# A change to a kernel

A Trainium2 kernel in raw Bass for eight cores. Each change is traced through the code before it is run; then its result is given, and at the end why.

## The inputs

From the reference program:

~~~python
kernel_name = 'mk_seq_preln_d1_jaxref_1024_4bc10d'
def setup_inputs(seed: int = 0):
    np.random.seed(seed)
    _w = jnp.asarray
    def _L0_attn_setup():
        import jax, jax.numpy as jnp
        import numpy as np
        B, T, C = (2, 2048, 1024)
        H, HS = (16, 64)
        key = jax.random.key(seed)
        k1, k2, k3, k4 = jax.random.split(key, 4)
        x = jax.random.normal(k1, (B, T, C), dtype=jnp.float32)
        w_qkv = jax.random.normal(k2, (H, 3 * HS, C), dtype=jnp.float32) * C ** (-0.5)
        w_proj = jax.random.normal(k3, (C, C), dtype=jnp.float32) * C ** (-0.5)
        b_proj = jax.random.normal(k4, (C,), dtype=jnp.float32) * 0.01
        return {'x': x, 'w_qkv': w_qkv, 'w_proj': w_proj, 'b_proj': b_proj}
    _L0_attn_in = _L0_attn_setup()
    def _L0_ffn_setup():
        import jax, jax.numpy as jnp
        import numpy as np
        D_IN, D_HID = (1024, 4096)
        def _ternary(key, shape):
            return jax.random.randint(key, shape, -1, 2).astype(jnp.float32)
        def _tlin(x, w, s):
            return jnp.einsum('bsi,oi->bso', x, w) * s
        key = jax.random.key(seed)
        ks = jax.random.split(key, 12)
        inv = lambda fan: 1.0 / np.sqrt(fan).astype(np.float32)
        return {'x': jax.random.normal(ks[0], (4, 2048, D_IN), dtype=jnp.float32), 'w1_w': _ternary(ks[1], (D_HID, D_IN)), 'w1_s': jax.random.uniform(ks[2], (D_HID,), dtype=jnp.float32) * inv(D_IN), 'w2_w': _ternary(ks[3], (D_HID, D_IN)), 'w2_s': jax.random.uniform(ks[4], (D_HID,), dtype=jnp.float32) * inv(D_IN), 'h1_w': _ternary(ks[5], (D_HID, D_HID)), 'h1_s': jax.random.uniform(ks[6], (D_HID,), dtype=jnp.float32) * inv(D_HID), 'h2_w': _ternary(ks[7], (D_HID, D_HID)), 'h2_s': jax.random.uniform(ks[8], (D_HID,), dtype=jnp.float32) * inv(D_HID), 'w3_w': _ternary(ks[9], (D_IN, D_HID)), 'w3_s': jax.random.uniform(ks[10], (D_IN,), dtype=jnp.float32) * inv(D_HID)}
    _L0_ffn_in = _L0_ffn_setup()
    _d = {
        "L0_attn_x": _L0_attn_in["x"],
        "L0_attn_w_qkv": _L0_attn_in["w_qkv"],
        "L0_attn_w_proj": _L0_attn_in["w_proj"],
        "L0_attn_b_proj": _L0_attn_in["b_proj"],
        "L0_ffn_w1_w": _L0_ffn_in["w1_w"],
        "L0_ffn_w1_s": _L0_ffn_in["w1_s"],
        "L0_ffn_w2_w": _L0_ffn_in["w2_w"],
        "L0_ffn_w2_s": _L0_ffn_in["w2_s"],
        "L0_ffn_h1_w": _L0_ffn_in["h1_w"],
        "L0_ffn_h1_s": _L0_ffn_in["h1_s"],
        "L0_ffn_h2_w": _L0_ffn_in["h2_w"],
        "L0_ffn_h2_s": _L0_ffn_in["h2_s"],
        "L0_ffn_w3_w": _L0_ffn_in["w3_w"],
        "L0_ffn_w3_s": _L0_ffn_in["w3_s"],
    }
    _x0 = _d["L0_attn_x"]
    _d["L0_attn_x"] = jax.random.normal(jax.random.fold_in(jax.random.key(seed), 1), (16, 2048, 1024), dtype=_x0.dtype)
    del _x0
    return _d
~~~

## The kernel

This version passes the check below. Parts that the changes do not touch are left out, as marked.

~~~python
from contextlib import ExitStack
import numpy as np
import concourse.bass as bass
import concourse.mybir as mybir
from concourse.bass_utils import run_bass_kernel_spmd
F32 = mybir.dt.float32
BF16 = mybir.dt.bfloat16
AF = mybir.ActivationFunctionType
ALU = mybir.AluOpType
AX = mybir.AxisListType
def real_cfg():
    return dict(B=2, T=2048, C=1024, H=16, DH=4096, SW=1024)
class Plan:
    def __init__(self, B, T, NHP, NTC, dist):
        NQT, self.NQC = T // 128, T // 512
# ... lines 16 to 46 stand in the diff
                for tt in range(NQC):
                    self.fill += [("q", g + 2, tt), ("k", g + 2, tt)]
            if g // 2 + 1 < G // 2:
# ... lines 50 to 56 stand in the diff
                for i in tiles:
                    lns += [("ln", 1, i), ("la", 1, i)]
            late = []
            tiles = dist(g)
            if tiles:
                late = [("pl", i) for i in tiles[:2]] + [None] * (20 if len(tiles) == 1 else 4)
                for i in tiles:
                    late += [("pb", i)] + [("pj", i, c) for c in range(4)]
                    if i + 2 in tiles:
                        late.append(("pl", i + 2))
                    late += [("pa", i)]
            items = [x for qc in range(NQC) for x in self.main(qc)]
            self.weave(g, items, [side, lns, late])
        while self.late:
            self.value(self.late.pop(0))
        for item in self.norms:
# ... lines 73 to 79 stand in the diff
            self.number[e] = n
            if kind in ("s1", "nt", "tr") or (kind == "pj" and e[2] == 0):
                k = 0 if ended[0] <= ended[1] else 1
                self.slot[e], self.before[e] = k, holder[k]
                holder[k] = e
                ended[k] = len(self.events) if kind == "pj" else at
# ... lines 86 to 93 stand in the diff
        self.events.append(event)
        if kind in ("q", "k", "v") and event[3] == 1:
            self.events.append((kind + "e",) + event[1:3])
        if kind == "nt":
            self.events.append(("nr",) + event[1:])
        if kind == "tr":
            self.events.append(("te", event[1]))
        if kind == "pj" and event[2] == 3:
            self.events.append(("res", event[1]))
    def main(self, qc):
        return [(qc, h, kt) for h in range(2) for kt in range(4 * qc + 4)]
    def qk(self, g, tt):
        return [(kind, g, tt, c) for kind in ("q", "k") for c in range(2)]
    def v(self, vg, tp):
        return [("v", vg, tp, c) for c in range(2)]
    def first_pass(self, g, qc):
        out = [("s1", g, qt, kc) for qt in range(4 * qc, 4 * qc + 4) for kc in range(qc + 1)]
        return out + [("nm", g, qc)]
    def pass_of(self, g):
        parts = [self.first_pass(g, qc) for qc in range(self.NQC)]
# ... lines 114 to 120 stand in the diff
                out.append(("ld", 0, i + 4))
# ... lines 122 to 132 stand in the diff
        pieces = []
        given = 0
        for n, (qc, h, kt) in enumerate(items):
            self.add("s2", g, qc, h, kt)
            self.late.append((g, qc, h, kt))
            for k, stream in enumerate(streams):
                upto = (n + 1) * len(stream) // len(items)
                for item in stream[done[k]:upto]:
                    if item:
                        self.add(*item)
                    if self.norms:
                        self.add(*self.norms.pop(0))
                done[k] = upto
            if pieces:
                self.add(*pieces.pop(0))
            elif given < (n + 1) * spare // len(items) and self.fill:
                unit = self.fill.pop(0)
                given += 1
                self.add(*unit, 0)
                pieces.append(unit + (1,))
            if len(self.late) > 3:
                last = self.value(self.late.pop(0))
                if last:
                    while pieces:
                        self.add(*pieces.pop(0))
                    if self.fill:
                        unit = self.fill.pop(0)
                        self.add(*unit, 0)
                        self.add(*unit, 1)
        while pieces:
            self.add(*pieces.pop(0))
        while self.fill:
            unit = self.fill.pop(0)
            self.add(*unit, 0)
            self.add(*unit, 1)
    def value(self, item):
        g, qc, h, kt = item
        self.add("av", g, qc, h, kt)
        if kt < 4 * qc + 3:
            return False
        while self.norms:
            self.add(*self.norms.pop(0))
        self.add("n0", g, qc, h)
        self.norms += [("n2", g, qc, h)] + [("n3", g, qc)] * h
        return True
def build(cfg):
    B, T, C, H, DH, SW = (cfg[k] for k in ("B", "T", "C", "H", "DH", "SW"))
    NCC, NQT, NQC, NHP, TOK, ND = C // 128, T // 128, T // 512, H // 2, B * T, DH // 128
    G, NSW = B * NHP, TOK // SW
    NTC, TH = SW // 128, SW // 512
# ... lines 183 to 192 left out
    plan = Plan(B, T, NHP, NTC, dist)
    num = plan.number
# ... lines 195 to 197 left out
        return dt(name, shape, F32, kind="ExternalInput").ap()
    x_in = inp("x", [TOK, C])
    wqk_in = inp("wqkT", [NHP, 128, NCC * 256])
    wv_in = inp("wvT", [NHP // 2, 128, NCC * 256])
# ... lines 202 to 209 left out
    ident_in = inp("ident", [128, 128])
    mask_in = inp("mask", [128, 128])
# ... lines 212 to 228 left out
    ident, mask = sb("ident_s", 128), sb("mask_s", 128)
# ... lines 230 to 244 left out
    QA = [sb(f"QA{k}", T) for k in range(3)]
    QB = [sb("QB0", T)]
    wqk = [sb(f"wqk{k}", NCC * 256) for k in range(2)]
    wv = [sb(f"wv{k}", NCC * 256) for k in range(2)]
    QB += [sb(f"QB{k}", T) for k in range(1, 3)]
    KA, KB = ([sb(f"{n}{k}", T) for k in range(3)] for n in ("KA", "KB"))
    Vb = [sb(f"V{k}", NQT * 2 * 192) for k in range(2)]
    Pt = [sb(f"Pt{k}", 512) for k in range(8)]
    nmz = [sb(f"nmz{k}", 512) for k in range(2)]
# ... lines 254 to 274 left out
    sums.append(sb("sums2", 512, F32))
# ... lines 276 to 297 left out
    spair = st.enter_context(nc.psum_tensor("spair", [128, 1024], F32)).ap()
    opair = st.enter_context(nc.psum_tensor("opair", [128, 1024], F32)).ap()
    sps = [spair[:, :512], spair[:, 512:]]
# ... lines 301 to 308 stand in the diff
    s_xa = [sem(f"xa_loaded{k}") for k in range(4)]
    s_st, s_mv = sem("ln_stats"), sem("ln_mean_var")
    s_ve, s_rs, s_ap = sem("ln_var_eps"), sem("ln_rstd"), sem("ln_applied")
    s_xt = [sem(f"xnT_written{k}") for k in range(2)]
    s_tr, s_te = sem("xn_transposed"), sem("xnT_copied")
    s_q, s_k, s_v = sem("q_chunk"), sem("k_chunk"), sem("v_pair")
    s_qe, s_ke, s_ve2 = sem("q_copied"), sem("k_copied"), sem("v_copied")
    s_s1, s_mx, s_nm = sem("scores1"), sem("part_max"), sem("row_max")
    s_nt, s_nr = sem("max_rows"), sem("max_rows_copied")
    s_s2, s_ex, s_av, s_o = sem("scores2"), sem("exp_done"), sem("value_step"), sem("value_done")
    s_n0 = sem("o_copied")
    s_n1, s_rc, s_n2, s_n3 = sem("l_transposed"), sem("l_recip"), sem("r_transposed"), sem("o_normalised")
    s_ot = [sem(f"oT_stored{k}") for k in range(4)]
    s_xb, s_bb = [sem(f"xb_loaded{k}") for k in range(2)], sem("xb_biased")
    s_ol, s_wp = [sem(f"oT_loaded{k}") for k in range(3)], sem("wproj_cast")
    s_xb2 = [sem(f"xb_late_loaded{k}") for k in range(3)]
    s_pj, s_x1 = sem("proj_tile"), sem("x1_ready")
    s_x1s = [sem(f"x1_stored{k}") for k in range(2)]
    s_xs = [sem(f"xn2_stored{k}") for k in range(2)]
    s_x1p = [sem(f"x1_late_stored{k}") for k in range(2)]
    s_xsp = [sem(f"xn2_late_stored{k}") for k in range(2)]
    s_xt2 = [sem(f"xln2_written{k}") for k in range(2)]
    s_wf = [sem(f"wf_loaded{k}") for k in range(3)]
    s_ga, s_gb, s_si, s_hm = sem("w1_group"), sem("w2_group"), sem("silu_done"), sem("h_done")
    s_g, s_ge = sem("h12_group"), sem("h12_gelu")
    s_y, s_ye, s_yt = sem("w3_group"), sem("y_done"), sem("y_transposed")
    s_x2l = [sem(f"x2_loaded{k}") for k in range(2)]
    s_x2, s_out = sem("x2_ready"), sem("out_stored")
    s_ws, s_wss = sem("weight_sums"), sem("weight_sums_stored")
    s_wh = [[sem(f"wf_half_loaded{k}{j}") for j in range(2)] for k in range(3)]
    s_sa, s_sb, s_sc = sem("sum_b11_b22"), sem("sum_b11_b12"), sem("diff_b12_b22")
    s_sd, s_se = sem("diff_b21_b11"), sem("sum_b21_b22")
    s_m, s_pc, s_pa = sem("product"), sem("product_copied"), sem("product_added")
    def psum_free(t, event):
        before = plan.before[event]
        if before is None:
            return
        kind = before[0]
        if kind == "s1":
            t.wait_ge(s_mx, num[before])
        elif kind == "nt":
            t.wait_ge(s_nr, 2 * num["nr", before[1], before[2]])
        elif kind == "tr":
            t.wait_ge(s_te, before[1] + 1)
        elif kind == "pj":
            t.wait_ge(s_x1, before[1] + 1)
        elif kind == "q":
            t.wait_ge(s_qe, 2 * num["qe", before[1], before[2]])
        elif kind == "k":
# ... lines 358 to 363 stand in the diff
        if b == 0:
            t.wait_ge(s_te, last + 1)
            return
        n = (b - 1) * NQT + last + 1
# ... lines 368 to 379 stand in the diff
        for n in range(0, ND, 4):
            casts.append(("w12", w12B[n:n + 4].rearrange("a p n -> (a p) n"),
                          w12_in[n:n + 4].rearrange("a p n -> (a p) n")))
        for name, to, of, count in (("h1", h1B, h1_in, ND), ("h2", h2B, h2_in, ND), ("w3", w3B, w3_in, NCC)):
            for n in range(0, count, 2):
                casts.append((name, to[n:n + 2].rearrange("a p n -> (a p) n"),
                              of[n:n + 2].rearrange("a p n -> (a p) n")))
        early = len(casts)
        started = -1
        given = 0
# ... lines 390 to 400 stand in the diff
            elif e[0] == "ve" and e[2] == 0 and 1 <= e[1] < G // 2 - 1:
                to = e[1] + 1
                p.wait_ge(s_v, num["ve", to - 2, NQT // 2 - 1])
                p.dma_start(out=wv[to % 2], in_=wv_in[to % (NHP // 2)]).then_inc(s_wv[to % 2], 16)
            elif e[0] == "zero":
                set_zero(p, e[1])
            if e[0] == "s2" and e[1] > 0 and e[3:] in ((0, 0), (1, 0)) and e[2] >= NQC - 2:
                part = 2 * (e[2] - NQC + 2) + e[3] + 1
                upto = (4 * (e[1] - 1) + part) * early // (4 * (G - 1))
                if upto > given:
                    p.wait_ge(s_ex, num[e] - 4)
                for name, to, of in casts[given:upto]:
                    p.dma_start(out=to, in_=of, max_dma_last_dim=8192).then_inc(s_cw[name], 16)
# ... lines 414 to 419 stand in the diff
                if n < NQT + 2:
                    p.wait_ge(s_tr, NQT)
                else:
                    p.wait_ge(s_xt[n % 2], 16 * ((n - NQT) // 2))
# ... lines 424 to 430 left out
        for oc in range(ND):
            for q in tiles_after(oc):
# ... lines 433 to 436 left out
                p.wait_ge(s_ap, B * NQT + q + 1)
# ... lines 438 to 444 left out
    def sum_e(p, s, layer, c):
        src = hT if layer == 0 else gT
# ... lines 447 to 451 left out
        else:
            p.wait_ge(s_m, 7 * NH * n - 1)
            p.wait_ge(s_ge, (s * 2 * ND) * TH + 4 * (4 * c + 4))
# ... lines 455 to 467 stand in the diff
            p.wait_ge(s_xb[q % 2], 16 * (q // 2 + 1))
        else:
            p.wait_ge(s_xb2[(q - NA) % 3], 16 * ((q - NA) // 3 + 1))
        p.tensor_tensor(out=xb(q), in0=xb(q), in1=bbc, op=ALU.add).then_inc(s_bb, 1)
    def normalise_row(p, q):
        n = B * NQT + q
        ln_scale(p, n)
        p.wait_ge(s_rs, n + 1)
        if q < 2:
            p.wait_ge(s_xt[q % 2], 16 * ((B - 1) * NQT // 2))
# ... lines 478 to 484 left out
    def ln_scale(p, n):
        p.wait_ge(s_mv, n + 1)
        p.tensor_scalar(out=vare[n % 2], in0=mv[n % 4][:, 1:2], scalar1=1e-5, scalar2=None,
                        op0=ALU.add).then_inc(s_ve, 1)
# ... lines 489 to 492 left out
    def ln_apply(eng, n, src, dst):
        eng.tensor_scalar(out=dst, in0=src, scalar1=mv[n % 4][:, 0:1], scalar2=rstd[n % 2],
                          op0=ALU.subtract, op1=ALU.mult).then_inc(s_ap, 1)
    def scale_out(p, event):
        g, qc = event[1:]
        u = g * NQC + qc
        p.wait_ge(s_n2, num["n2", g, qc, 1])
        p.wait_ge(s_n0, num["n0", g, qc, 1])
# ... lines 501 to 503 left out
    def sync_program(e):
        started = False
        for ev in plan.events:
            if ev[0] == "ld":
                n = ev[1] * NQT + ev[2]
# ... lines 509 to 511 left out
            elif ev[0] == "ln" and not started:
                started = True
                for dst, src in ((identf, ident_in), (w1sv, w1s), (w2sv, w2s), (h1sv, h1s), (h2sv, h2s),
                                 (w3sv, w3s), (bbc, bproj_bc)):
                    e.dma_start(out=dst, in_=src).then_inc(s_constf, 16)
# ... lines 517 to 522 left out
            elif ev[0] == "n3":
                g, qc = ev[1:3]
                u = g * NQC + qc
                e.wait_ge(s_n3, num[ev])
                e.dma_start(out=oT_hbm[g % NHP][:, g // NHP * T + qc * 512: g // NHP * T + qc * 512 + 512],
                            in_=oT[u % 4]).then_inc(s_ot[u % 4], 16)
            elif ev[0] == "pl":
                q = ev[1]
                if q == 0:
                    e.wait_ge(s_ap, B * NQT)
                    for k in range(4):
                        e.wait_ge(s_ot[k], 16 * ((G - NHP) * NQC // 4))
                load_tile(e, q)
            elif ev[0] == "pa":
                q = ev[1]
                store_x1(e, q)
                e.wait_ge(s_ap, B * NQT + q + 1)
                if q == 0:
                    e.wait_ge(s_v, num["ve", (G - NHP) // 2 - 1, NQT // 2 - 1])
                    e.wait_ge(s_k, num["ke", G - NHP - 1, NQC - 1])
# ... lines 543 to 548 left out
        e.wait_ge(s_k, plan.total["ke"])
        e.wait_ge(s_v, plan.total["ve"])
        for s in range(NSW):
            for n in range(W12N):
                if s == 0 and n == 0:
                    e.wait_ge(s_cw["w12"], 16 * (ND // 4))
                if s == 0 and n == 2:
                    e.wait_ge(s_av, plan.total["av"])
# ... lines 557 to 566 left out
                if s == 0 and n == 2:
                    for k in range(4):
                        e.wait_ge(s_ot[k], 16 * (G * NQC // 4))
# ... lines 570 to 577 left out
            for layer, (name, src) in enumerate((("h1", h1B), ("h2", h2B))):
                if s == 0:
                    e.wait_ge(s_cw[name], 16 * (ND // 2))
                for oc in range(ND):
# ... lines 582 to 589 left out
                    e.dma_start(out=wf[nw % 3][:, :ND * 128], in_=src[order(oc)]).then_inc(s_wf[nw % 3], 16)
# ... lines 591 to 647 left out
    def load_xln2(e, s):
# ... lines 649 to 657 left out
        for i in range(NTC):
            q = s * NTC + i
            e.dma_start(out=xln2.rearrange("p (cc x) -> p cc x", x=SW)[:, :, i * 128:(i + 1) * 128],
# ... lines 661 to 683 left out
    def proj_qk(t, kind, g, tt, c):
        b = g // NHP
        if c == 0:
            t.wait_ge(s_wqk[g % 2], 16 * (g // 2 + 1))
            ln_ready(t, b, 4 * tt + 3)
# ... lines 689 to 695 stand in the diff
            m.then_inc(s_q if kind == "q" else s_k, 1)
    def proj_v(t, vg, tp, c):
        b = vg * 2 // NHP
        tok = 2 * tp + c
        if c == 0:
            t.wait_ge(s_wv[vg % 2], 16 * (vg // 2 + 1))
# ... lines 702 to 708 stand in the diff
            m.then_inc(s_v, 1)
    def turn_rows(t, event):
        i = event[1]
        t.wait_ge(s_ap, i + 1)
        psum_free(t, event)
        to = slot(event).bitcast(BF16)
        for cc in range(NCC):
            m = t.transpose(to[:, cc * 128:(cc + 1) * 128], xn[i % 2][:, cc * 128:(cc + 1) * 128], ident)
        m.then_inc(s_tr, 1)
    def scores1(t, event):
        g, qt, kc = event[1:]
        k3 = g % 3
        diag = kc == qt // 4
        w = (qt % 4 + 1) * 128 if diag else 512
        t.wait_ge(s_qe, 2 * num["qe", g, qt // 4])
        t.wait_ge(s_ke, 2 * num["ke", g, qt // 4])
        psum_free(t, event)
        pair = ((QB[k3][64:128], KB[k3][64:128]), (QA[k3][0:64], KA[k3][0:64]))
        for i, (q, k) in enumerate(pair):
# ... lines 728 to 733 stand in the diff
        m.then_inc(s_s1, 1)
    def max_rows(t, event):
        g, qc = event[1:]
        t.wait_ge(s_nm, num["nm", g, qc])
        psum_free(t, event)
        z = nmz[num[event] % 2]
        for j in range(4):
            m = t.matmul(slot(event)[:, j * 128:(j + 1) * 128], z[:, j * 128:(j + 1) * 128], ident,
                         start=True, stop=True)
        m.then_inc(s_nt, 1)
    def scores2(t, event):
        g, qc, h, kt = event[1:]
        n = num[event]
        if kt == 0 and h == 0:
# ... lines 748 to 753 stand in the diff
        m = t.matmul(sps[n % 2][:, :512 - off], k[g % 3][:, kt * 128:(kt + 1) * 128],
                     q[g % 3][:, qc * 512 + off: qc * 512 + 512], start=True, stop=not diag)
        if diag:
            m = t.matmul(sps[n % 2][:, :128], mask, ident, start=False, stop=True)
        m.then_inc(s_s2, 1)
    def values(t, event):
        g, qc, h, kt = event[1:]
        n = num["s2", g, qc, h, kt]
        last = kt == 4 * qc + 3
        off = max(0, kt - 4 * qc) * 128
        if kt == 0:
            if g * NQC + qc > 0:
                before = (g, qc - 1) if qc > 0 else (g - 1, NQC - 1)
                emptied = num["n0", g, qc, 0] if h == 1 else num[("n0",) + before + (1,)]
                t.wait_ge(s_n0, emptied)
                t.wait_ge(s_n1, emptied)
            elif h == 1:
# ... lines 771 to 777 stand in the diff
        m = t.matmul(ops[:, off:512], v, Pt[n % 8][:, :512 - off], start=(kt == 0), stop=last)
        m.then_inc(s_av, 1)
    def proj_piece(t, to, q, c):
        oh, half = c // 2, c % 2
        for cc in range(half * (NCC // 2), (half + 1) * (NCC // 2)):
            m = t.matmul(to[:, oh * 512:(oh + 1) * 512], oTl[q % 3][:, cc * 128:(cc + 1) * 128],
                         wprojS[:, cc * C + oh * 512: cc * C + oh * 512 + 512],
                         start=(cc == 0), stop=(cc == NCC - 1))
# ... lines 786 to 801 left out
    def order(i):
        return i // 2 + i % 2 * NH
    def part_of(src, k, n, d, count=1):
        return src.rearrange("p (d x) -> p d x", x=SW)[:, k * NH + d: k * NH + d + count, n * 512:(n + 1) * 512]
    def sum_of(kind, d, count=1):
        if kind == "a":
            where, d = high, d
        elif kind == "b":
# ... lines 810 to 815 left out
    def strassen_product(t, s, layer, pair, k, w):
        i = PRODUCTS[k]
        src = hT if layer == 0 else gT
# ... lines 819 to 828 left out
        for d in range(NH):
# ... lines 830 to 839 left out
            x = (part_of(src, 1, 1, d) if i == 5 else part_of(src, 0, 0, d) if i == 2 else
                 part_of(src, 0, 1, d) if i == 3 else part_of(src, 1, 0, d) if i == 4 else
                 sum_of({1: "a", 6: "b", 7: "e"}[i], d))
            m = t.matmul(bank(i), w[:, d * 128:(d + 1) * 128], x[:, 0],
                         start=(d == 0), stop=(d == NH - 1))
        m.then_inc(s_m, 1)
# ... lines 846 to 852 stand in the diff
            elif e[0] == "v":
                proj_v(t, *e[1:])
            elif e[0] == "tr":
# ... lines 856 to 858 left out
            elif e[0] == "nt":
                max_rows(t, e)
            elif e[0] == "s2":
# ... lines 862 to 864 left out
            elif e[0] == "pj":
                q, c = e[1:]
                if c == 0:
# ... lines 868 to 870 left out
                    psum_free(t, e)
                proj_piece(t, slot(("pj", q, 0)), q, c)
        t.wait_ge(s_mx, plan.total["s1"])
        t.wait_ge(s_nr, 2 * plan.total["nr"])
        t.wait_ge(s_x1, NA)
        nw, full, halves = 0, [0, 0, 0], [[0, 0], [0, 0], [0, 0]]
        for s in range(NSW):
            for n in range(W12N):
                full[nw % 3] += 1
                t.wait_ge(s_wf[nw % 3], 16 * full[nw % 3])
                for o in range(2):
                    oc = 2 * n + o
                    u = s * ND + oc
                    for th in range(TH):
# ... lines 885 to 887 left out
                        for part in range(2):
                            if u > 0:
                                if part == 0:
# ... lines 891 to 895 left out
                            for cc in range(NCC):
                                w = o * 2 * NCC * 128 + part * NCC * 128 + cc * 128
                                m = t.matmul(fb(2 * part + th), wf[nw % 3][:, w:w + 128],
                                             xln2[:, cc * SW + th * 512: cc * SW + th * 512 + 512],
                                             start=(cc == 0), stop=(cc == NCC - 1))
                            m.then_inc(s_ga if part == 0 else s_gb, 1)
                    if s == 0:
                        for q in tiles_after(oc):
                            t.wait_ge(s_ol[q % 3], 16 * (q // 3 + 1))
                            if q == NA:
                                t.wait_ge(s_ex, plan.total["s2"])
# ... lines 907 to 913 left out
            for layer in range(2):
                src = hT if layer == 0 else gT
# ... lines 916 to 924 left out
                for oc in range(ND):
# ... lines 926 to 933 left out
                    for th in range(TH):
                        if oc >= 2:
                            t.wait_ge(s_ge, (u - 2) * TH + th + 1)
                        for dc in range(ND):
                            m = t.matmul(fb((oc % 2) * 2 + th), wf[nw % 3][:, dc * 128:(dc + 1) * 128],
                                         src[:, dc * SW + th * 512: dc * SW + th * 512 + 512],
# ... lines 940 to 965 left out
    def ln_stats(v, n, src):
        for k in range(NST):
            m = v.bn_stats(stats[n % 2][:, k * 6:(k + 1) * 6], src[:, k * 512:(k + 1) * 512])
# ... lines 969 to 973 left out
    def part_max(v, event):
        g, qt, kc = event[1:]
        qc, j = qt // 4, qt % 4
        w = (j + 1) * 128 if kc == qc else 512
        pm = pmax[(g * NQC + qc) % 2]
        v.wait_ge(s_s1, num[event])
        src = slot(event).rearrange("p (h x) -> p h x", x=512)[:, :, :w]
        v.tensor_reduce(out=pm.rearrange("p (j h k) -> p j h k", h=2, k=4)[:, j, :, kc:kc + 1], in_=src,
                        axis=AX.X, op=ALU.max, negate=True).then_inc(s_mx, 1)
    def row_max(v, event):
        g, qc = event[1:]
# ... lines 985 to 990 stand in the diff
        with nc.allow_low_precision(reason="the row maximum only shifts the exponent"):
            v.tensor_reduce(out=z.unsqueeze(3), in_=pm, axis=AX.X, op=ALU.min, negate=False).then_inc(s_nm, 1)
    def normalise(v, event):
        step, g, qc, h = event
        n = num[event]
        lo, ro = (64, 0) if h == 0 else (0, 64)
        l, o = slice(lo, lo + 64), slice(ro, ro + 64)
        u = g * NQC + qc
        if step == "n0":
            v.wait_ge(s_av, num["av", g, qc, h, 4 * qc + 3])
            v.transpose(lt[o], ops[l]).then_inc(s_n1, 1)
        else:
            v.wait_ge(s_n1, n)
            v.reciprocal(rc[o], lt[o].rearrange("p (j x) -> p j x", x=32)[:, :, 0]).then_inc(s_rc, 1)
            v.wait_ge(s_rc, n)
# ... lines 1006 to 1018 stand in the diff
                v.wait_ge(s_xa[n % 4], 16 * (n // 4 + 1))
                ln_stats(v, n, xa[n % 4])
            elif e[0] == "la" and e[1] == 0:
                n = e[2]
                v.wait_ge(s_rs, n + 1)
# ... lines 1024 to 1031 stand in the diff
                row_max(v, e)
            elif e[0] in ("n0", "n2"):
                normalise(v, e)
            elif e[0] == "res":
                residual(v, e[1], slot(("pj", e[1], 0)))
        for s in range(NSW):
            for oc in range(ND):
                for th in range(TH):
                    n = (s * ND + oc) * TH + th
                    if n == 0 or n == (ND - 4) * TH:
                        v.wait_ge(s_n3, G * NQC)
                        for k in range(4):
                            v.wait_ge(s_ot[k], 16 * (G * NQC // 4))
# ... lines 1045 to 1087 left out
    def sum_a(v, s, layer, c):
        src, n = (hT, gT)[layer], (s - 1) * 2 + layer
# ... lines 1090 to 1096 left out
        v.tensor_tensor(out=sum_of("a", 4 * c, 4), in0=part_of(src, 0, 0, 4 * c, 4), in1=part_of(src, 1, 1, 4 * c, 4),
                        op=ALU.add).then_inc(s_sa, 1)
    def sum_b(v, s, layer, c):
        src, n = (hT, gT)[layer], (s - 1) * 2 + layer
# ... lines 1101 to 1105 left out
        v.tensor_tensor(out=sum_of("b", 4 * c, 4), in0=part_of(src, 0, 0, 4 * c, 4), in1=part_of(src, 0, 1, 4 * c, 4),
                        op=ALU.add).then_inc(s_sb, 1)
    def diff_c(v, s, layer, c):
        src, n = (hT, gT)[layer], (s - 1) * 2 + layer
        v.wait_ge(s_sb, n * CH + c + 1)
        v.tensor_tensor(out=part_of(src, 0, 1, 4 * c, 4), in0=part_of(src, 0, 1, 4 * c, 4),
                        in1=part_of(src, 1, 1, 4 * c, 4), op=ALU.subtract).then_inc(s_sc, 1)
    def diff_d(v, s, layer, c):
        src, n = (hT, gT)[layer], (s - 1) * 2 + layer
        sum_e(v, s, layer, c)
        v.wait_ge(s_se, n * CH + c + 1)
        v.tensor_tensor(out=part_of(src, 1, 0, 4 * c, 4), in0=part_of(src, 1, 0, 4 * c, 4),
                        in1=part_of(src, 0, 0, 4 * c, 4), op=ALU.subtract).then_inc(s_sd, 1)
# ... lines 1119 to 1153 left out
    def add_product3(v, pairs):
        v.wait_ge(s_pc, 3 * pairs + 2)
        v.tensor_tensor(out=sums[2], in0=bank(5), in1=sums[2], op=ALU.add).then_inc(s_pa, 1)
        v.wait_ge(s_pa, 8 * pairs + 2)
        v.tensor_tensor(out=sums[0], in0=bank(3), in1=sums[0], op=ALU.add).then_inc(s_pa, 1)
    def add_product6(v, pairs):
        v.wait_ge(s_m, 7 * pairs + 5)
        v.wait_ge(s_pa, 8 * pairs + 4)
        v.tensor_tensor(out=sums[0], in0=bank(6), in1=sums[0], op=ALU.add).then_inc(s_pa, 1)
    def add_product7(v, pairs):
        v.wait_ge(s_m, 7 * pairs + 6)
        v.tensor_tensor(out=sums[1], in0=bank(7), in1=sums[1], op=ALU.add).then_inc(s_pa, 1)
    def add_product4(v, pairs):
        v.wait_ge(s_pc, 3 * pairs + 3)
        v.wait_ge(s_pa, 8 * pairs + 6)
        v.tensor_tensor(out=sums[1], in0=sums[2], in1=sums[1], op=ALU.add).then_inc(s_pa, 1)
        v.tensor_tensor(out=sums[2], in0=bank(2), in1=sums[2], op=ALU.add).then_inc(s_pa, 1)
    def final_add(v, f):
# ... lines 1172 to 1175 left out
        v.tensor_tensor(out=cols, in0=(spair if f % 2 == 0 else opair).rearrange("p (i c) -> p i c", c=128)[:, :NTC],
                        in1=cols, op=ALU.add).then_inc(s_x2, 1)
    def residual(v, q, src):
# ... lines 1179 to 1182 left out
        elif q >= NA + 2:
            v.wait_ge(s_x1p[q % 2], 16 * ((q - NA) // 2))
        if q >= 2:
            v.wait_ge(s_ap, B * NQT + q - 1)
# ... lines 1187 to 1192 stand in the diff
                g, tt = e[1:]
                a.wait_ge(s_q, num[e])
# ... lines 1195 to 1210 stand in the diff
                a.copy(xnT[0].rearrange("p (cc x) -> p cc x", x=T)[:, :, i * 128:(i + 1) * 128],
# ... lines 1212 to 1218 stand in the diff
                    a.wait_ge(s_av, num["av", 2 * vg - 3, NQC - 1, 1, NQT - 1])
                a.copy(dst, src).then_inc(s_ve2, 1)
            elif e[0] == "nr":
# ... lines 1222 to 1227 stand in the diff
                g, qc, h = e[1:]
                o = slice(64 * h, 64 * h + 64)
                u = g * NQC + qc
                a.wait_ge(s_av, num["av", g, qc, h, 4 * qc + 3])
                if u >= 2 and h == 0:
                    a.wait_ge(s_n3, u - 1)
                a.copy(oc_[u % 2][o], ops[o]).then_inc(s_n0, 1)
            elif e[0] == "s2":
                g, qc, h, kt = e[1:]
                n = num[e]
                w = 512 - max(0, kt - 4 * qc) * 128
# ... lines 1239 to 1241 left out
                a.activation(out=Pt[n % 8][:, :w], in_=sps[n % 2][:, :w], func=AF.Exp).then_inc(s_ex, 1)
        a.wait_ge(s_constf, 16 * 7)
        a.wait_ge(s_av, plan.total["av"])
        for s in range(NSW):
# ... lines 1246 to 1253 left out
            for layer in range(2):
                dst, scale = (gT, h1sv) if layer == 0 else (hT, h2sv)
                for pair in range(NH if s > 0 else 0):
# ... lines 1257 to 1263 left out
                    a.copy(sums[0], bank(1)).then_inc(s_pc, 1)
                    a.wait_ge(s_m, 7 * pairs + 4)
                    a.wait_ge(s_ge, gelus)
                    a.copy(sums[2], bank(3)).then_inc(s_pc, 1)
                    for added, of, half, th in ((3, 2, 0, 1), (5, 0, 1, 1), (7, 1, 0, 0), (8, 2, 1, 0)):
                        if added == 7:
                            a.wait_ge(s_m, 7 * pairs + 7)
                            a.wait_ge(s_ge, gelus + 1)
                            a.copy(sums[2], bank(4)).then_inc(s_pc, 1)
# ... lines 1273 to 1278 left out
                for i in range(ND):
                    oc = order(i)
                    for th in range(TH):
                        n = (layer * ND + i) * TH + th
                        a.wait_ge(s_g, n + 1)
                        if n == 0:
                            a.wait_ge(s_ap, B * NQT + NT)
# ... lines 1286 to 1306 left out
def make_inputs(cfg, full_inputs):
    B, T, C, H, DH = (cfg[k] for k in ("B", "T", "C", "H", "DH"))
    NCC, NHP, ND = C // 128, H // 2, DH // 128
# ... lines 1310 to 1318 left out
    ident = np.eye(128, dtype=np.float32)
    wqkv = f32("L0_attn_w_qkv").reshape(NHP, 2, 3, 64, NCC, 128)
    wqk = wqkv[:, :, 0:2].transpose(0, 5, 4, 2, 1, 3)
    wv = wqkv[:, :, 2].reshape(NHP // 2, 2, 2, 64, NCC, 128).transpose(0, 5, 4, 1, 2, 3)
    wproj = f32("L0_attn_w_proj").reshape(C, NCC, 128).transpose(2, 1, 0)
    w12 = np.concatenate([blocks(f32("L0_ffn_w1_w")), blocks(f32("L0_ffn_w2_w"))], axis=2)
    common = dict(
        ident=ident, mask=np.triu(np.ones((128, 128), dtype=np.float32), k=1) * -1.0e9,
# ... lines 1327 to 1340 left out
def kernel(L0_attn_x, L0_attn_w_qkv, L0_attn_w_proj, L0_attn_b_proj,
# ... lines 1342 to 1358 left out
    B, T, C = cfg["B"], cfg["T"], cfg["C"]
    outs = [r["out"].reshape(B, T, C) for r in res.results]
    return np.concatenate(outs, axis=0)
~~~

## The check

Each version is built for the chip and then run in the instruction-level simulator with its race detector on. The run must end, and the outputs must be finite and agree with the reference within bounds. A version can fail by a data race, a semaphore race, a deadlock, NaN or inf, wrong values, a read of memory that it has not written, or a refusal by the build. The simulator fills memory that was never written with NaN and refuses most reads of bytes that still belong to an earlier tile.

## Change 1, to the kernel above

~~~diff
--- before.py
+++ after.py
@@ -16,31 +16,16 @@
         NQC = self.NQC
         G = B * NHP
         self.events, self.late, self.norms, self.fill = [], [], [], []
-        for i in range(4):
-            self.add("ld", 0, i)
-        for item in self.prepare(0, NQT):
-            self.add(*item)
-        second = self.pass_of(1)
-        for qc in range(NQC):
-            side = []
-            if qc + 1 < NQC:
-                side += self.prepare(qc + 1, NQT)
-            if qc == NQC - 1:
-                for c in range(1, NQC):
-                    side += self.qk(1, c) + second[c]
-                for c in range(NQC):
-                    side += self.qk(2, c)
-                for tp in range(NQT // 4):
-                    side += self.v(1, tp)
-            elif qc == NQC - 2:
-                side += self.qk(1, 0) + second[0]
-            self.weave(0, self.main(qc), [side])
-        for g in range(1, G):
+        self.opening(NQT)
+        for g in range(G):
             side, lns = [], []
+            if g == 0:
+                side = self.first_pass(0, NQC - 1)
+                side.insert(4, ("nt", 0, NQC - 2))
             if g + 1 < G:
                 for part in self.pass_of(g + 1):
                     side += part
-                side.insert(4, ("nt", g, NQC - 1))
+                side.insert(4 if g else 4 * NQC + 6, ("nt", g, NQC - 1))
             else:
                 side = [None] * 4 + [("nt", g, NQC - 1)] + [None] * 40
             if g + 2 < G:
@@ -50,7 +35,7 @@
                 half = NQT // 4
                 for tp in range(half * (g % 2), half * (g % 2) + half):
                     self.fill.insert(3 * (tp % half) + 2, ("v", g // 2 + 1, tp))
-            if g < NHP - 1 and B > 1:
+            if 0 < g < NHP - 1 and B > 1:
                 each = -(-NQT // (NHP - 3))
                 tiles = range((g - 1) * each, min(g * each, NQT))
                 lns = [("ld", 1, i) for i in tiles]
@@ -73,7 +58,8 @@
             self.add(*item)
         self.number, self.slot, self.before = {}, {}, {}
         last = {}
-        holder, ended = [None, None, None], [0, 0]
+        holder, ended = [None] * 5, [0, 0]
+        units, second = 0, False
         for at, e in enumerate(self.events):
             kind = e[0]
             n = last[kind] = last.get(kind, 0) + 1
@@ -86,8 +72,14 @@
             elif kind == "res":
                 ended[self.slot["pj", e[1], 0]] = at
             elif kind in ("q", "k", "v") and e[3] == 0:
-                self.before[e] = holder[2]
-                holder[2] = e
+                k = 0 if second else units % 3
+                units += 1
+                self.slot[e[:3]], self.before[e] = k, holder[2 + k]
+                holder[2 + k] = e
+            elif kind == "s2":
+                second = True
+                if n <= 2:
+                    self.before[e] = holder[2 + n]
         self.total = last
     def add(self, *event):
         kind = event[0]
@@ -114,7 +106,7 @@
         for qc in range(self.NQC - 1):
             parts[qc + 1].insert(4, ("nt", g, qc))
         return parts
-    def prepare(self, qc, NQT):
+    def rows(self, qc, NQT):
         out = []
         for i in range(4 * qc, 4 * qc + 4):
             if i + 4 < NQT:
@@ -122,11 +114,26 @@
             out.append(("ln", 0, i))
             if i > 4 * qc:
                 out += [("la", 0, i - 1), ("tr", i - 1)]
-        out += [("la", 0, 4 * qc + 3), ("tr", 4 * qc + 3)]
-        if qc < 3:
-            out.append(("zero", qc))
-        return (out + self.qk(0, qc) + self.v(0, 2 * qc) + self.v(0, 2 * qc + 1) + self.first_pass(0, qc)
-                + [("nt", 0, qc)])
+        return out + [("la", 0, 4 * qc + 3), ("tr", 4 * qc + 3)]
+    def opening(self, NQT):
+        for i in range(4):
+            self.add("ld", 0, i)
+        self.add("zero", 0)
+        self.add("zero", 1)
+        for item in self.rows(0, NQT):
+            self.add(*item)
+        for qc in range(self.NQC):
+            units = (self.qk(0, qc) + self.v(0, 2 * qc) + self.qk(1, qc) + self.v(0, 2 * qc + 1))
+            if qc == 1:
+                units.insert(6, ("zero", 2))
+            rows = self.rows(qc + 1, NQT) if qc + 1 < self.NQC else []
+            scores = self.first_pass(0, qc - 1) if qc > 0 else []
+            if qc > 1:
+                scores.insert(4, ("nt", 0, qc - 2))
+            streams = [s for s in (units, rows, scores) if s]
+            order = [((n + 1) / len(s), k, n) for k, s in enumerate(streams) for n in range(len(s))]
+            for _, k, n in sorted(order):
+                self.add(*streams[k][n])
     def weave(self, g, items, streams):
         done = [0] * len(streams)
         spare = max(0, len(self.fill) - 2 * self.NQC)
@@ -301,8 +308,8 @@
     ops, fillb = opair[:, :512], opair[:, 512:]
     def sem(name):
         return st.enter_context(nc.semaphore(name))
-    s_const, s_constf, s_half = sem("const_cast"), sem("const_loaded"), sem("half_set")
-    s_zero, s_one = sem("zeros_set"), sem("ones_set")
+    s_ident, s_mask, s_constf, s_half = sem("ident_cast"), sem("mask_cast"), sem("const_loaded"), sem("half_set")
+    s_zero, s_one, s_vone, s_nmz = sem("zeros_set"), sem("ones_set"), sem("v_ones_set"), sem("nmz_zeroed")
     s_wqk = [sem(f"wqk_loaded{k}") for k in range(2)]
     s_wv = [sem(f"wv_loaded{k}") for k in range(2)]
     s_cw = {n: sem(f"{n}_cast") for n in ("w12", "h1", "h2", "w3")}
@@ -358,6 +365,8 @@
             t.wait_ge(s_ke, 2 * num["ke", before[1], before[2]])
         else:
             t.wait_ge(s_ve2, num["ve", before[1], before[2]])
+    def unit_bank(*unit):
+        return (fillb, sps[0], sps[1])[plan.slot[unit]]
     def slot(event):
         return ring[plan.slot[event]]
     def ln_ready(t, b, last):
@@ -368,12 +377,10 @@
         t.wait_ge(s_xt[0], 16 * ((n + 1) // 2))
         t.wait_ge(s_xt[1], 16 * (n // 2))
     def pool_program(p):
-        p.dma_start(out=ident, in_=ident_in).then_inc(s_const, 16)
-        p.dma_start(out=mask, in_=mask_in).then_inc(s_const, 16)
+        p.dma_start(out=ident, in_=ident_in).then_inc(s_ident, 16)
         p.dma_start(out=wqk[0], in_=wqk_in[0]).then_inc(s_wqk[0], 16)
+        p.dma_start(out=mask, in_=mask_in).then_inc(s_mask, 16)
         p.dma_start(out=wv[0], in_=wv_in[0]).then_inc(s_wv[0], 16)
-        p.dma_start(out=wqk[1], in_=wqk_in[1]).then_inc(s_wqk[1], 16)
-        p.dma_start(out=wv[1], in_=wv_in[1]).then_inc(s_wv[1], 16)
         p.memset(half, -0.5).then_inc(s_half, 1)
         p.wait_ge(s_half, 1)
         casts = []
@@ -390,11 +397,15 @@
         for e in plan.events:
             if e[0] == "s2" and e[1] > started:
                 g = started = e[1]
+                if g == 0:
+                    p.dma_start(out=wv[1], in_=wv_in[1]).then_inc(s_wv[1], 16)
+                    p.wait_ge(s_k, num["ke", 0, NQC - 1])
+                    p.dma_start(out=wqk[0], in_=wqk_in[2 % NHP]).then_inc(s_wqk[0], 16)
                 if g == G - NHP:
                     p.wait_ge(s_k, num["ke", g - 1, NQC - 1])
                     p.wait_ge(s_v, num["ve", g // 2 - 1, NQT // 2 - 1])
                     p.dma_start(out=wprojS, in_=wproj_in, max_dma_last_dim=8192).then_inc(s_wp, 16)
-            elif e[0] == "qe" and e[2] == 0 and 1 <= e[1] < G - 1:
+            elif e[0] == "qe" and e[2] == 0 and 2 <= e[1] < G - 1:
                 to = e[1] + 1
                 p.wait_ge(s_k, num["ke", to - 2, NQC - 1])
                 p.dma_start(out=wqk[to % 2], in_=wqk_in[to % NHP]).then_inc(s_wqk[to % 2], 16)
@@ -414,6 +425,8 @@
                 given = upto
             elif e[0] == "ln":
                 ln_scale(p, e[1] * NQT + e[2])
+                if e[1:] == (0, 1):
+                    p.dma_start(out=wqk[1], in_=wqk_in[1]).then_inc(s_wqk[1], 16)
             elif e[0] == "la" and e[1] > 0:
                 n = e[1] * NQT + e[2]
                 p.wait_ge(s_rs, n + 1)
@@ -455,13 +468,8 @@
         p.tensor_tensor(out=sum_of("e", 4 * c, 4), in0=part_of(src, 1, 0, 4 * c, 4), in1=part_of(src, 1, 1, 4 * c, 4),
                         op=ALU.add).then_inc(s_se, 1)
     def set_zero(p, k):
-        p.memset(QA[k], 0.0)
-        p.memset(QB[k], 0.0)
-        p.memset(KA[k], 0.0)
-        if k == 0:
-            p.memset(nmz[0], 0.0)
-            p.memset(nmz[1], 0.0)
-        p.memset(KB[k], 0.0).then_inc(s_zero, 1)
+        p.memset(QA[k], 0.0).then_inc(s_zero, 1)
+        p.memset(QB[k], 0.0).then_inc(s_zero, 1)
     def add_bias(p, q):
         p.wait_ge(s_constf, 16 * 7)
         if q < NA:
@@ -689,7 +697,7 @@
             psum_free(t, (kind, g, tt, 0))
         part = 0 if kind == "q" else 1
         for cc in range(c * (NCC // 2), (c + 1) * (NCC // 2)):
-            m = t.matmul(fillb, wqk[g % 2][:, cc * 256 + part * 128: cc * 256 + part * 128 + 128],
+            m = t.matmul(unit_bank(kind, g, tt), wqk[g % 2][:, cc * 256 + part * 128: cc * 256 + part * 128 + 128],
                          xnT[b % 2][:, cc * T + tt * 512: cc * T + tt * 512 + 512],
                          start=(cc == 0), stop=(cc == NCC - 1))
         if c == 1:
@@ -702,7 +710,7 @@
             ln_ready(t, b, tok + 1)
             psum_free(t, ("v", vg, tp, 0))
         for cc in range(NCC):
-            m = t.matmul(fillb[:, c * 256: c * 256 + 256],
+            m = t.matmul(unit_bank("v", vg, tp)[:, c * 256: c * 256 + 256],
                          xnT[b % 2][:, cc * T + tok * 128: cc * T + tok * 128 + 128],
                          wv[vg % 2][:, cc * 256:(cc + 1) * 256], start=(cc == 0), stop=(cc == NCC - 1))
         if c == 1:
@@ -728,6 +736,8 @@
             m = t.matmul(slot(event)[:, i * 512: i * 512 + w], q[:, qt * 128:(qt + 1) * 128],
                          k[:, kc * 512: kc * 512 + w], start=True, stop=not diag)
         if diag:
+            if qt == 0 and g == 0:
+                t.wait_ge(s_mask, 16)
             for i in range(2):
                 m = t.matmul(slot(event)[:, i * 512 + w - 128: i * 512 + w], ident, mask,
                              start=False, stop=True)
@@ -748,6 +758,11 @@
             t.wait_ge(s_nr, 2 * num["nr", g, qc])
         if n > 2:
             t.wait_ge(s_ex, n - 2)
+        else:
+            psum_free(t, event)
+        if kt == 0 and qc == 0 and g < 3:
+            t.wait_ge(s_zero, 2 * (g + 1))
+            t.wait_ge(s_one, 2 * (g + 1))
         q, k = (QA, KA) if h == 0 else (QB, KB)
         off = max(0, kt - 4 * qc) * 128
         diag = kt >= 4 * qc
@@ -771,7 +786,7 @@
                 t.wait_ge(s_n0, 1)
                 t.wait_ge(s_n1, 1)
             if g % 2 == 0 and qc == 0 and h == 0:
-                t.wait_ge(s_one, 2)
+                t.wait_ge(s_vone, 2)
             t.wait_ge(s_ve2, num["ve", g // 2, 2 * qc + 1])
         t.wait_ge(s_ex, n)
         v = Vb[g // 2 % 2][:, (kt * 2 + g % 2) * 192 + 64 * h:(kt * 2 + g % 2) * 192 + 64 * h + 128]
@@ -846,7 +861,7 @@
     def fb(i):
         return ring[i // 2][:, i % 2 * 512: i % 2 * 512 + 512]
     def tensor_program(t):
-        t.wait_ge(s_const, 32)
+        t.wait_ge(s_ident, 16)
         for e in plan.events:
             if e[0] in ("q", "k"):
                 proj_qk(t, *e)
@@ -985,6 +1000,8 @@
         n = num[event]
         if n > 2:
             v.wait_ge(s_nt, n - 2)
+        else:
+            v.wait_ge(s_nmz, n)
         v.wait_ge(s_mx, num["s1", g, 4 * qc + 3, qc])
         pm = pmax[(g * NQC + qc) % 2].rearrange("p (j h k) -> p j h k", h=2, k=4)[:, :, :, :qc + 1]
         z = nmz[n % 2].rearrange("p (j x) -> p j x", x=128)[:, :, 0:65:64]
@@ -1006,13 +1023,10 @@
             if u >= 1 and h == 0:
                 v.wait_ge(s_n3, u)
             v.transpose(rt[o], rc[o].unsqueeze(2).broadcast_to([64, 16, 32])).then_inc(s_n2, 1)
-    def set_ones(v, k):
-        v.wait_ge(s_zero, k + 1)
-        v.memset(KA[k][64:65], 1.0)
-        v.memset(KB[k][0:1], 1.0).then_inc(s_one, 1)
     def vector_program(v):
         for k in range(2):
-            v.memset(Vb[k].rearrange("p (a x) -> p a x", x=192)[:, :, 64:128], 1.0).then_inc(s_one, 1)
+            v.memset(nmz[k], 0.0).then_inc(s_nmz, 1)
+            v.memset(Vb[k].rearrange("p (a x) -> p a x", x=192)[:, :, 64:128], 1.0).then_inc(s_vone, 1)
         for e in plan.events:
             if e[0] == "ln":
                 n = e[1] * NQT + e[2]
@@ -1024,8 +1038,6 @@
                 if n >= 2:
                     v.wait_ge(s_tr, n - 1)
                 ln_apply(v, n, xa[n % 4], xn[n % 2])
-            elif e[0] == "zero":
-                set_ones(v, e[1])
             elif e[0] == "s1":
                 part_max(v, e)
             elif e[0] == "nm":
@@ -1187,6 +1199,11 @@
         v.tensor_tensor(out=x1(q), in0=src[:, :C], in1=xb(q), op=ALU.add).then_inc(s_x1, 1)
         v.wait_ge(s_x1, q + 1)
         ln_stats(v, B * NQT + q, x1(q))
+    def set_ones(a, k):
+        if k == 0:
+            a.wait_ge(s_ident, 16)
+        a.copy(KA[k][64:128], ident[64:128, 64:65].broadcast_to([64, T])).then_inc(s_one, 1)
+        a.copy(KB[k][0:64], ident[0:64, 0:1].broadcast_to([64, T])).then_inc(s_one, 1)
     def scalar_program(a):
         for e in plan.events:
             if e[0] == "qe":
@@ -1195,16 +1212,18 @@
                 if g >= 3:
                     a.wait_ge(s_s2, num["s2", g - 3, NQC - 1, 1, NQT - 1])
                 else:
-                    a.wait_ge(s_zero, g + 1)
-                a.mul(QA[g % 3][0:64, tt * 512:(tt + 1) * 512], fillb[0:64], 0.125).then_inc(s_qe, 1)
-                a.mul(QB[g % 3][64:128, tt * 512:(tt + 1) * 512], fillb[64:128], 0.125).then_inc(s_qe, 1)
+                    a.wait_ge(s_zero, 2 * (g + 1))
+                src = unit_bank("q", g, tt)
+                a.mul(QA[g % 3][0:64, tt * 512:(tt + 1) * 512], src[0:64], 0.125).then_inc(s_qe, 1)
+                a.mul(QB[g % 3][64:128, tt * 512:(tt + 1) * 512], src[64:128], 0.125).then_inc(s_qe, 1)
             elif e[0] == "ke":
                 g, tt = e[1:]
                 a.wait_ge(s_k, num[e])
-                if g < 3:
-                    a.wait_ge(s_one, 3 + g)
-                a.copy(KA[g % 3][0:64, tt * 512:(tt + 1) * 512], fillb[0:64]).then_inc(s_ke, 1)
-                a.copy(KB[g % 3][64:128, tt * 512:(tt + 1) * 512], fillb[64:128]).then_inc(s_ke, 1)
+                src = unit_bank("k", g, tt)
+                a.copy(KA[g % 3][0:64, tt * 512:(tt + 1) * 512], src[0:64]).then_inc(s_ke, 1)
+                a.copy(KB[g % 3][64:128, tt * 512:(tt + 1) * 512], src[64:128]).then_inc(s_ke, 1)
+            elif e[0] == "zero":
+                set_ones(a, e[1])
             elif e[0] == "te":
                 i = e[1]
                 a.wait_ge(s_tr, i + 1)
@@ -1212,7 +1231,7 @@
                        slot(("tr", i)).bitcast(BF16)[:, :C].rearrange("p (cc x) -> p cc x", x=128)).then_inc(s_te, 1)
             elif e[0] == "ve":
                 vg, tp = e[1:]
-                src = fillb.rearrange("p (a h d) -> p a h d", h=2, d=64)
+                src = unit_bank("v", vg, tp).rearrange("p (a h d) -> p a h d", h=2, d=64)
                 dst = Vb[vg % 2].rearrange("p (a h d) -> p a h d", h=3, d=64)[:, 4 * tp:4 * tp + 4, 0:3:2, :]
                 a.wait_ge(s_v, num[e])
                 if vg >= 2:
@@ -1222,6 +1241,8 @@
                 g, qc = e[1:]
                 src = slot(("nt", g, qc))
                 a.wait_ge(s_nt, num[e])
+                if g < 3:
+                    a.wait_ge(s_zero, 2 * (g + 1))
                 a.copy(QB[g % 3][0:1, qc * 512:(qc + 1) * 512], src[0:1, 0:512]).then_inc(s_nr, 1)
                 a.copy(QA[g % 3][64:65, qc * 512:(qc + 1) * 512], src[64:65, 0:512]).then_inc(s_nr, 1)
             elif e[0] == "n0":
~~~

### Trace

1. Hunks in order.
- Plan: `opening` projects pairs 0 and 1 before any `s2`; the main loop starts at g=0; the side stream is rebuilt with `nt` inserts at 4 and `4 * NQC + 6`.
- Plan numbering: `holder` grows to 5; q/k/v units before the first `s2` rotate over three banks, recorded in `slot[e[:3]]`; the first two `s2` get a `before`.
- `prepare` becomes `rows` plus `opening`.
- Semaphores: `s_const` is split into `s_ident` and `s_mask`; `s_vone` and `s_nmz` are new.
- `unit_bank` maps slots to `fillb, sps[0], sps[1]`.
- Pool: weight loads of `wqk[1]`, `wv[1]` and pair 2's `wqk[0]` move; `set_zero` clears only QA and QB, two increments per k.
- Tensor: projections write `unit_bank`; mask wait; `scores2` gains `psum_free`, `s_zero` and `s_one` waits; `values` waits on `s_vone`.
- Vector: zeroes `nmz`, and `row_max` waits on `s_nmz`; its `set_ones` is removed.
- Scalar: `set_ones` by broadcast copy; `qe`, `ke`, `ve` read `unit_bank`; `nr` waits on `s_zero`.

2. Opening order, with NQT=16 and NQC=4. Each qc gives units q(0), k(0), v(0,2qc), q(1), k(1), v(0,2qc+1), six units and 12 half events. Over four qc that is 24 units, numbered 0 to 23. Inserting `("zero", 2)` at index 6 for qc=1 falls between v(0,2) and q(1,1), so no unit is split. The `units % 3` rotation gives unit 0 `fillb`, unit 1 `sps[0]`, unit 2 `sps[1]`, and finally unit 21 = q(1,3) `fillb`, unit 22 = k(1,3) `sps[0]`, unit 23 = v(0,7) `sps[1]`. For a middle unit, 12 takes `fillb` and waits for the copy of unit 9. Reuse within the rotation is covered by `self.slot[e[:3]], self.before[e] = k, holder[2 + k]`.

3. After the opening, `holder[3]` is k(1,3) (k=1, `sps[0]`) and `holder[4]` is v(0,7) (k=2, `sps[1]`). Does the handover to the score banks match? For the first score, `self.before[e] = holder[2 + n]`. The counter is `last.get(kind, 0) + 1`, so the first `s2` has n=1 and gets `holder[3]`, k(1,3). But `scores2` writes `sps[n % 2]`, which for n=1 is `sps[1]`, the bank of v(0,7). The second, n=2, gets v(0,7) and writes `sps[0]`. The two are crossed.

4. Might another wait cover v(0,7) anyway? For `s2` (0,0,0,0), n=1, the tensor engine meets:
- `t.wait_ge(s_nr, 2 * num["nr", g, qc])` for (0,0). Its `nt` is inserted among the scores of qc=2, a whole qc step earlier.
- `psum_free`, kind "k": `s_ke` at 2·8=16, which is the copy of k(1,3).
- `s_zero` at 2 and `s_one` at 2, both from the start of the opening.

ScalarE is a strict FIFO, and its plan order puts `ke` (1,3) ahead of `ve` (0,7). So `s_ke` = 16 says nothing about the later copy. None of the four waits reaches it.

5. Might the event order keep them apart in time? In the last qc, units has 12 entries and scores 13+1=14. The tail by fraction is v(0,7,0) at 11/12, an `s1` at 13/14, v(0,7,1) at 1, then `nm` at 1. The event `("ve", 0, 7)` follows v(0,7,1). Then `weave` adds `("s2", 0, 0, 0, 0)` first. On the tensor queue nothing lies between v(0,7,1) and this `s2`. ScalarE must wait `a.wait_ge(s_v, num[e])` for v(0,7) to finish and then read all of `sps[1]`. TensorE can issue `m = t.matmul(sps[n % 2][:, :512 - off], ..., start=True` into the same 512 columns straight away. A TensorE write and a ScalarE read of one bank have no order. As the Trainium skill's PSUM page states, such an overlap in bank and quadrant is a collision and wrong data. The matmul with `start=True` would also overwrite the V values not yet copied.

6. Remaining places. `row_max` n=1 uses `nmz[1]`, while `s_nmz` >= 1 covers only `nmz[0]`. Its other wait, `s_mx`, is raised by Vector reductions queued after both memsets, and the VectorE queue is strict FIFO. That `s_mx` wait therefore comes after the clearing.

7. Ones rows: `ident[64:128, 64:65]` is 1 at partition 64 and 0 below it, so KA row 64 is ones and rows 65 to 127 are zeros. `ident[0:64, 0:1]` does the same for KB row 0. The halves written by `ke` are disjoint partitions, so dropping the KA and KB memsets and the `s_one` wait in `ke` leaves no uncovered byte. Readers in `scores2` wait on `s_one` at 2, 4 and 6.

8. QA and QB: `qe` and `nr` wait on `s_zero` at 2(g+1) before writing over zeros. Since `scores1` reads only the halves written by `qe` and `ke`, it needs no ones.

9. Weights: `wqk[0]` is refilled after `s_k` reaches num ke(0,3)=7. K completions alternate 0,1, so 7 includes pair 0's last k and, on the in-order array, its q. Pair 2 then waits for 32. `wqk[1]` is loaded at ln (0,1), before pair 1 waits for 16. `wv[1]` is loaded at the first `s2`, before any v(1,·) in the fill.

10. `nt` (0,3): in the side stream `nm` (0,3) is at index 17 and the insert at 22, well ahead of the qc=3 scores that begin after 48 items. Nothing here points to a deadlock. The mask is waited for at the first diagonal, and later uses follow on the same queue.

11. Weighing: the crossed holders leave the first score matmul unordered against the copy of v(0,7), on every schedule, since the order lacks any wait. It is the earliest fault found, and none of the other places produced one. The race detector should report TensorE's write of `sps[1]` against ScalarE's `ve` read, a data race, before any output values are compared.

Verdict before the run: it fails with a data race (chance of passing: 4 in 100).

### Result

The version failed with a data race.

~~~text
PsumBankConflict: PSUM bank conflict (core 0): Activation READ(spair) and the earlier PE WRITE(spair) both use PSUM bank 5, partitions 0-31, and nothing orders them: the earlier instruction is PE instruction #466 and engine Activation is only synchronized with PE instructions through #464.
Prior Instruction I-778 :  PE Matmult out=[dt.float32@spair_set+512:[[1024, 128], [1, 128]]] in=[dt.bfloat16@ident_s_43_set:[[128, 128], [1, 128]], dt.bfloat16@mask_s_44_set:[[128, 128], [1, 128]]] start_tensor_calc=False stop_tensor_calc=True tile_size=(128, 128) tile_position=(0, 0)  update:S[scores2]++1
Current Instruction I-43510 : ACT TensorCopy out=[dt.bfloat16@V0_77_set+5376:[[6144, 128], [192, 4], [128, 2], [1, 64]]] in=[dt.float32@spair_set+512:[[1024, 128], [1, 512]]]  update:S[v_copied]++1
~~~

## Trying a fix

Steps 3 to 5 found this fault: the current Activation read of `spair_set+512` into V0 is `ve` (0,7), and prior PE instruction #466, updating `scores2`, belongs to the first `s2`, in `sps[1]`. Each of the first two `s2` events must get the holder of the bank it writes.

~~~diff
--- before.py
+++ after.py
@@ -80,5 +80,5 @@
                 second = True
                 if n <= 2:
-                    self.before[e] = holder[2 + n]
+                    self.before[e] = holder[5 - n]
         self.total = last
     def add(self, *event):
~~~

With `5 - n`, the first `s2` waits on `s_ve2` for v(0,7) in `sps[1]`, and the second waits on `s_ke` for k(1,3) in `sps[0]`. Both copies depend only on projections already queued ahead, so no cycle arises. The similar mismatch between `s_nmz` and `nmz[1]` is covered by `s_mx`. The remaining risk is a fault in the new g=0 weave or its weight reloads that this early stop hid; the counts found there agree, so a pass is likely. Chance of passing: 87 in 100.

The patched version passed the check.

By the code, each of the first two `s2` events now waits for the copy of the last unit in the bank it writes, and the pass agrees with that; the patched version was not run on a chip. The patch cures the fault. It keeps the three-bank rotation and only exchanges two waits. The one that matters is the first score's wait for the copy of v(0,7). The second score was ordered before the patch too, because ScalarE copies k(1,3) ahead of v(0,7), whose copy it waited for. The `else` branch `v.wait_ge(s_nmz, n)` still names a count short of `nmz[1]` for n=1 and rests on the queue order before `s_mx`.

## Why change 1 failed

The rule that decides the case is on the Trainium skill's PSUM page: a TensorE write and a ScalarE read of one bank and quadrant need an order. Before the change every q, k and v projection went to `fillb`, so no copy of one read `sps`, and the first two scores needed no wait for one. A chip could be harmed too, by a collision or by overwritten V values (not run).

The trace in hindsight. The forecast of the trace was right, and by the real cause. Step 3 decided it; steps 4 and 5 showed that no other wait reaches the copy and that no tensor work lies between v(0,7,1) and the first score. These numbers hold when recounted: 24 units, 12 half events per qc, 14 score entries at qc=3, `s_ke` at 16, `num` of ke(0,3) at 7, 48 items before qc=3, and inserts leaving `nm` at 17 and `nt` at 22.

The pass of the patched version settles, for the simulator, the doubts of steps 6 to 10 on `nmz`, the ones rows, the zeros, the weight reloads and the `nt` order; those lines are unchanged there. Steps 4 and 5 took the left-out `s2` branch of `tensor_program` to add no wait; the message, which finds nothing that orders the pair, agrees.

To carry over. When PSUM banks pass from one rotating use to another, compute for each first new writer the bank it really indexes, with the counter's true starting value, and check that some wait orders it after the last reader of that same bank. The wait may name that reader itself or anything that is sure to complete after it.
